# A change to a kernel

A Trainium2 kernel in Tile. Each change is traced through the code before it is run; then its result is given, and at the end why.

## The inputs

From the reference program:

~~~python
kernel_name = 'mk_seq_postln_d1_jaxref_r8_93a8d7'
~~~

The reference program's inputs, by name, type and shape:

~~~text
L0_attn_hidden_states: float32 [2, 512, 512]
L0_attn_Wq: float32 [512, 4096]
L0_attn_bq: float32 [4096]
L0_attn_Wk: float32 [512, 1024]
L0_attn_bk: float32 [1024]
L0_attn_Wv: float32 [512, 1024]
L0_attn_bv: float32 [1024]
L0_attn_Wo: float32 [4096, 512]
L0_attn_bo: float32 [512]
L0_ffn_W_base: float32 [512, 512]
L0_ffn_b_base: float32 [512]
L0_ffn_lora_A: float32 [16, 8, 512]
L0_ffn_lora_B: float32 [16, 512, 8]
L0_ffn_router_W: float32 [16, 512]
L0_ffn_router_b: float32 [16]
L0_ffn_domain_prior: float32 [16]
L0_ffn_active: int32 [4]
~~~

## The kernel

This version passes the check below. Parts that the changes do not touch are left out, as marked.

~~~python
from contextlib import ExitStack
import concourse.bass as bass
import concourse.tile as tile
from concourse import mybir
from concourse.bass import ds, ts
from concourse.masks import make_identity
from concourse._compat import with_exitstack
F32 = mybir.dt.float32
I32 = mybir.dt.int32
AF = mybir.ActivationFunctionType
ALU = mybir.AluOpType
AX = mybir.AxisListType
P = 128
H = 32
G = 8
R = H // G
D = 128
HALF = D // 2
THETA = 10000.0
MASKED = -3.0e38
LN_EPS = 1e-5
PRIOR_EPS = 1e-12
SCALING = 2.0
# ... lines 24 to 46 left out
):
    nc = tc.nc
    B, S, HID = x.shape
    NT = B * S // P
    TPB = S // P
    KC = HID // P
    E_TOT, RK, _ = lora_A.shape
    O = W_base.shape[0]
    OC = O // P
    EA = active.shape[0]
    EAR = EA * RK
    NU = G * B
    BJ = O // P
    BLK = 32
    QB = P // BLK
    UNIT = S // BLK
    VG = 2
    VN = VG * D
    SCALE = 1.0 / float(D) ** 0.5
    xf = x.flatten_outer_dims()
    outf = out.flatten_outer_dims()
    const = ctx.enter_context(tc.tile_pool(name="const", bufs=1))
    wow = ctx.enter_context(tc.tile_pool(name="wow", bufs=2))
    work = ctx.enter_context(tc.tile_pool(name="work", bufs=2))
    small = ctx.enter_context(tc.tile_pool(name="small", bufs=8))
    ps_q = ctx.enter_context(tc.tile_pool(name="ps_q", bufs=1, space=bass.MemoryType.PSUM))
    ps_k = ctx.enter_context(tc.tile_pool(name="ps_k", bufs=1, space=bass.MemoryType.PSUM))
    ps_sc = ctx.enter_context(tc.tile_pool(name="ps_sc", bufs=2, space=bass.MemoryType.PSUM))
    ps_ctx = ctx.enter_context(tc.tile_pool(name="ps_ctx", bufs=1, space=bass.MemoryType.PSUM))
    ps_wo = ctx.enter_context(tc.tile_pool(name="ps_wo", bufs=1, space=bass.MemoryType.PSUM))
    dram = ctx.enter_context(tc.tile_pool(name="dram", bufs=2, space=bass.MemoryType.DRAM))
    x_sb = const.tile([P, NT, HID], F32, name="x_sb")
    rope_sb = const.tile([P, 2, S], F32, name="rope_sb")
    bqkT = const.tile([P, H + G], F32, name="bqkT")
    arT = const.tile([P, KC, EAR + EA], F32, name="arT")
    bmT = const.tile([EAR + 1, O], F32, name="bmT")
    lp_bc = const.tile([P, EA], F32, name="lp_bc")
    ident = const.tile([P, P], F32, name="ident")
    maskw = const.tile([P, S], F32, name="maskw")
    eps_sb = const.tile([P, 1], F32, name="eps_sb")
    zt = [const.tile([P, QB, TPB - 1 + par, QB, BLK], F32, name=f"zt_{par}") for par in range(2)]
    proj_stack = ExitStack()
    proj = proj_stack.enter_context(tc.tile_pool(name="proj", bufs=1))
    wts = proj_stack.enter_context(tc.tile_pool(name="wts", bufs=2))
    xT = proj.tile([P, KC, B * S], F32, name="xT")
    xs = proj.tile([P, B, 4, KC // 2, S // 2], F32, name="xs")
    setup_stack = ExitStack()
    setup = setup_stack.enter_context(tc.tile_pool(name="setup", bufs=1))
    wqk = {}
    wos = {}
    wvs = {}
    def load_k(g):
        wk_g = wts.tile([P, KC, D], F32, tag="wk_g", name=f"wk_{g}")
        nc.sync.dma_start(out=wk_g, in_=Wk[:, ts(g, D)].rearrange("(c p) n -> p c n", p=P))
        wqk["k", g] = wk_g
    def load_q(g, k):
        wq_g = wts.tile([P, KC, 2 * D], F32, tag="wq_g", name=f"wq_{g}_{k}", bufs=3)
        lo = (g * R + 2 * k) * D
        nc.sync.dma_start(out=wq_g, in_=Wq[:, lo : lo + 2 * D].rearrange("(c p) n -> p c n", p=P))
        wqk["q", g, k] = wq_g
    def load_wo(g, key=None):
        wo_g = wow.tile([P, R, HID], F32, tag="wo_g", name=f"wo_{key or g}")
        nc.sync.dma_start(out=wo_g, in_=Wo[ts(g, R * D), :].rearrange("(r p) n -> p r n", p=P))
        wos[key or g] = wo_g
    def load_wv(gg):
        wv_g = wts.tile([P, KC, VN], F32, tag="wv_g", name=f"wv_{gg}", bufs=1)
        nc.sync.dma_start(out=wv_g, in_=Wv[:, ts(gg, VN)].rearrange("(c p) n -> p c n", p=P))
        bv_g = wts.tile([P, VN], F32, tag="bv_g", name=f"bv_{gg}")
        nc.sync.dma_start(out=bv_g, in_=bv[ts(gg, VN)].partition_broadcast(P))
        wvs[gg] = wv_g, bv_g
    def load_x(t, n):
        nc.sync.dma_start(
            out=x_sb[:, t : t + n, :], in_=xf[t * P : (t + n) * P, :].rearrange("(t p) n -> p t n", p=P))
    make_identity(nc, ident)
    nc.gpsimd.memset(maskw, 0.0)
    tri = setup.tile([P, QB, BLK], F32, name="tri")
# ... lines 123 to 132 left out
    bqk = setup.tile([H + G, D], F32, name="bqk")
# ... lines 134 to 145 left out
    bo_bc = setup.tile([P, HID], F32, name="bo_bc")
# ... lines 147 to 150 left out
    act_e = setup.tile([EA, 1], I32, name="act_e")
    act_er = setup.tile([EAR, 1], I32, name="act_er")
    act_p = setup.tile([P, EA], I32, name="act_p")
# ... lines 154 to 158 left out
    lane = setup.tile([P, 1], I32, name="lane")
    nc.gpsimd.iota(lane, pattern=[[0, 1]], base=0, channel_multiplier=1)
    a_act = setup.tile([EAR, HID], F32, name="a_act")
    r_act = setup.tile([EA, HID], F32, name="r_act")
    rb_act = setup.tile([EA, 1], F32, name="rb_act")
    pr_act = setup.tile([EA, 1], F32, name="pr_act")
    b_act = setup.tile([P, EA, BJ * RK], F32, name="b_act")
    def gather_experts():
        def non_negative(idx, n, m, name):
            lift = setup.tile([n, m], I32, name=f"lift_{name}")
            nc.vector.tensor_scalar(lift, idx, 0.0, float(E_TOT), ALU.is_lt, ALU.mult)
            full = setup.tile([n, m], I32, name=f"full_{name}")
            nc.vector.tensor_tensor(full, idx, lift, ALU.add)
            return full
# ... lines 173 to 175 left out
        rank = setup.tile([EAR, 1], I32, name="rank")
        nc.vector.tensor_single_scalar(rank, lane[:EAR, :], RK - 1, op=ALU.bitwise_and)
        idx_a = setup.tile([EAR, 1], I32, name="idx_a")
        row_a = setup.tile([EAR, 1], I32, name="row_a")
        nc.vector.tensor_scalar(row_a, full_er, float(RK), None, ALU.mult)
        nc.vector.tensor_tensor(idx_a, row_a, rank, ALU.add)
        row_b = setup.tile([P, EA], I32, name="row_b")
        nc.vector.tensor_scalar(row_b, full_p, float(P), None, ALU.mult)
        idx_b = setup.tile([P, EA], I32, name="idx_b")
        nc.vector.tensor_tensor(idx_b, row_b, lane.to_broadcast([P, EA]), ALU.add)
        def gather(dst, src, idx):
            nc.gpsimd.indirect_dma_start(
                out=dst, out_offset=None, in_=src,
                in_offset=bass.IndirectOffsetOnAxis(ap=idx, axis=0),
            )
# ... lines 191 to 196 left out
    def transpose_token_tile(dst, src, pool, tag, copy):
        tp = pool.tile([P, KC, P], F32, tag=tag, name="tp")
        for c in range(KC):
            nc.tensor.transpose(tp[:, c, :], src[:, ts(c, P)], ident)
        copy(dst, tp)
    b_jar = setup.tile([P, BJ, EA, RK], F32, name="b_jar")
    def lora_weights(step):
        if step == 0:
            ta = ps_wo.tile([P, KC, EAR], F32, tag="wx", name="ta")
# ... lines 206 to 209 left out
        elif step == 1:
            tr = ps_wo.tile([P, KC, EA], F32, tag="wx", name="tr")
# ... lines 212 to 214 left out
        else:
            tbm = ps_wo.tile([EAR, BJ, P], F32, tag="wx", name="tbm")
# ... lines 217 to 220 left out
    def prior_weights(step):
        if step == 0:
            pr_eps = setup.tile([EA, 1], F32, name="pr_eps")
            nc.vector.tensor_scalar(pr_eps, pr_act, PRIOR_EPS, None, ALU.add)
            pr["lp"] = setup.tile([EA, 1], F32, name="lp")
            nc.scalar.activation(pr["lp"], pr_eps, AF.Ln)
        elif step == 1:
            lpb = setup.tile([EA, 1], F32, name="lpb")
            nc.vector.tensor_tensor(lpb, pr["lp"], rb_act, ALU.add)
            ones = setup.tile([EA, P], F32, name="ones")
            nc.vector.memset(ones, 1.0)
            pr["rep"] = setup.tile([EA, P], F32, name="lp_rep")
            nc.vector.tensor_scalar(pr["rep"], ones, lpb, None, ALU.mult)
        else:
            pl = ps_wo.tile([P, EA], F32, tag="wx", name="pl")
# ... lines 236 to 242 left out
    sc = {}
# ... lines 244 to 248 left out
    psc = {}
    ctxT = {}
    pwo = {}
    def unit(u):
        return u // B, u % B
    parts = [(u, i) for u in range(NU) for i in ((2, 3, 0, 1) if u == NU - 1 else range(TPB))]
    def v_mm(gg, t, c, pool, tag):
        if c == 0:
            psq["v", gg, t] = pool.tile([P, VN], F32, tag=tag, name="pv")
        nc.tensor.matmul(
            psq["v", gg, t], lhsT=xT[:, c, ts(t, P)], rhs=wvs[gg][0][:, c, :], start=(c == 0), stop=(c == KC - 1))
    def v_out(gg, t):
        v_sb[gg, t] = work.tile([P, VN], F32, tag="v", name=f"v_{gg}_{t}", bufs=11)
        nc.vector.tensor_tensor(v_sb[gg, t], psq["v", gg, t], wvs[gg][1], ALU.add)
    in_psum = set()
    def proj_mm(key, pool, tag, wt, cols, b, c):
        if c == 0:
            psq[key] = pool.tile([P, S], F32, tag=tag, name="pp")
            in_psum.add(key)
        nc.tensor.matmul(
            psq[key], lhsT=wt[:, c, cols], rhs=xT[:, c, ts(b, S)], start=(c == 0), stop=(c == KC - 1))
    def rope_step(key, bias_col, part, dst):
        q = psq[key]
        lo, hi = slice(0, HALF), slice(HALF, P)
        b_ap = bqkT[:, bias_col : bias_col + 1]
        if part == 0:
            ropes[key] = proj.tile([P, S], F32, tag="t2", name="t2", bufs=2)
        t2 = ropes[key]
        if part == 0:
            nc.vector.scalar_tensor_tensor(
                t2[lo, :], q[hi, :], b_ap[hi, :], rope_sb[hi, 1, :], ALU.add, ALU.mult)
        elif part == 1:
            nc.vector.scalar_tensor_tensor(
                t2[hi, :], q[lo, :], b_ap[lo, :], rope_sb[lo, 1, :], ALU.add, ALU.mult)
        else:
            t1 = proj.tile([P, S], F32, tag="raw0", name="t1", bufs=2) if key in in_psum else q
            nc.vector.scalar_tensor_tensor(t1, q, b_ap, rope_sb[:, 0, :], ALU.add, ALU.mult)
            nc.gpsimd.tensor_tensor(
                dst, t1[:].rearrange("p (n s) -> p n s", s=BLK), t2[:].rearrange("p (n s) -> p n s", s=BLK), ALU.add)
    def k_mm(u, c):
        g, b = unit(u)
        proj_mm(("k", u), ps_k, "k", wqk["k", g], slice(0, D), b, c)
    def k_rope(u, part):
        if part == 0:
            kT[u] = work.tile([P, UNIT, BLK], F32, tag="kT", name=f"kT_{u}")
        rope_step(("k", u), H + unit(u)[0], part, kT[u])
    def q_mm(u, r, c, pool, tag):
        g, b = unit(u)
        proj_mm(("q", u, r), pool, tag, wqk["q", g, r // 2], ts(r % 2, D), b, c)
    CH = KC // 2
    TH = S // 2
    ws = {}
    halves = {}
    def x_sums(b, step):
        b11, b12, b21, b22 = (
            xT[:, CH * k : CH * (k + 1), b * S + a * TH : b * S + (a + 1) * TH] for k in range(2) for a in range(2))
        t1, t2, t3, t4 = (xs[:, b, k] for k in range(4))
        nc.vector.tensor_tensor(
            *((t1, b12, b11), (t2, b22, t1), (t3, b22, b12), (t4, b21, t2))[step], ALU.subtract)
    def w_block(g, k, head, c_half):
        return wqk["q", g, k][:, CH * c_half : CH * (c_half + 1), ts(head, D)]
    def strassen_sums(engine, a11, a12, a21, a22, s1, s2, s4):
        engine.tensor_tensor(s1, a21, a22, ALU.add)
        engine.tensor_tensor(s2, s1, a11, ALU.subtract)
        engine.tensor_tensor(s4, a12, s2, ALU.subtract)
        engine.tensor_tensor(a21, a11, a21, ALU.subtract)
    def w_sums(g, k):
        w = ws[g, k] = proj.tile([P, 3, CH, D], F32, tag=f"ws{k}", name=f"ws_{g}_{k}")
        strassen_sums(
            nc.gpsimd, *(w_block(g, k, h, c) for h in range(2) for c in range(2)), *(w[:, n] for n in range(3)))
    def product(ps, wt, xt, start):
        for c in range(CH):
            nc.tensor.matmul(
                ps, lhsT=wt[:, c, :], rhs=xt[:, c, :], start=start and c == 0, stop=c == CH - 1,
                skip_group_check=True)
    def q_products(u, k, step):
        g, b = unit(u)
        key = u, k
        w = ws[g, k]
        x1, x2 = (xT[:, CH * c : CH * (c + 1), ts(b, S)] for c in range(2))
        if step == 1:
            halves[key] = {"qx": ps_q.tile([P, TH], F32, tag="qx", name="qx")}
            product(halves[key]["qx"], w_block(g, k, 0, 0), x1[:, :, :TH], True)
        elif step == 2:
            halves[key]["qy"] = ps_q.tile([P, TH], F32, tag="qy", name="qy")
            product(halves[key]["qy"], w_block(g, k, 0, 1), x2[:, :, :TH], True)
        elif step == 6:
            product(halves[key]["qx"], w[:, 1], xs[:, b, 1], False)
        elif step == 5:
            product(halves[key]["qy"], w[:, 0], xs[:, b, 0], True)
        elif step == 7:
            product(halves[key]["qx"], w_block(g, k, 1, 0), xs[:, b, 2], False)
        elif step == 4:
            product(halves[key]["qx"], w_block(g, k, 1, 1), xs[:, b, 3], False)
        else:
            product(halves[key]["qy"], w[:, 2], x2[:, :, TH:], False)
    def q_copy(u, k, name):
        if name == "c21":
            nc.scalar.copy(psq["q", u, 2 * k + 1][:, :TH], halves[u, k]["qx"])
            return
        part = halves[u, k][name] = proj.tile([P, TH], F32, tag=name, name=name)
        nc.scalar.copy(part, halves[u, k]["qx"])
    def q_sum(u, k, step):
        key = u, k
        z = halves[key]
        if step == 0:
            psq["q", u, 2 * k] = proj.tile([P, S], F32, tag="raw0", name="q0", bufs=2)
            nc.vector.tensor_tensor(psq["q", u, 2 * k][:, :TH], z["qy"], z["p1"], ALU.add)
        elif step == 2:
            psq["q", u, 2 * k + 1] = proj.tile([P, S], F32, tag="raw1", name="q1")
            nc.vector.tensor_tensor(psq["q", u, 2 * k + 1][:, TH:], z["qy"], z["u3"], ALU.add)
        else:
            nc.vector.tensor_tensor(psq["q", u, 2 * k][:, TH:], z["qy"], z["u2"], ALU.add)
    def q_rope(u, r, part):
        if u not in qT:
            qT[u] = work.tile([P, UNIT, R, BLK], F32, tag="qT", name=f"qT_{u}")
        rope_step(("q", u, r), unit(u)[0] * R + r, part, qT[u][:, :, r, :])
    def width(s):
        p, n = divmod(s, QB)
        return p, n, (parts[p][1] * QB + n + 1) * BLK
    def score(s):
        p, n, w = width(s)
        u, i = parts[p]
        sc[s] = ps_sc.tile([P, S], F32, tag="sc", name="sc")
        nc.tensor.matmul(
            sc[s][:, :w], lhsT=qT[u][:, i * QB + n].rearrange("p r s -> p (r s)"),
            rhs=kT[u][:].rearrange("p n s -> p (n s)")[:, :w], start=True, stop=True)
    def masked_max(s):
        w = width(s)[2]
        nmax[s] = small.tile([P, 1], F32, tag="nmax", name="nmax")
        nc.vector.tensor_tensor_reduce(
            sc[s][:, :w], sc[s][:, :w], maskw[:, S - w :], -SCALE, -MASKED, ALU.add, ALU.min, nmax[s])
    def exponentials(s):
        w = width(s)[2]
        ptile[s] = work.tile([P, S], F32, tag="p", name=f"p_{s}", bufs=4)
        rden[s] = small.tile([P, 1], F32, tag="den", name="den")
        nc.scalar.activation(
            ptile[s][:, :w], sc[s][:, :w], AF.Exp, bias=nmax[s], scale=-1.0, accum_out=rden[s])
    def reciprocals(s):
        nc.vector.reciprocal(rden[s], rden[s])
    def normalise(s):
        w = width(s)[2]
        nc.scalar.activation(ptile[s][:, :w], ptile[s][:, :w], AF.Copy, scale=rden[s])
    def blocks_transposed(s):
        p, n, w = width(s)
        i = parts[p][1]
        z, last = zt[i % 2], TPB - 2 + i % 2
        if i:
            nc.vector.transpose(
                z[:, :, last - i : last, n, :].rearrange("p q j s -> p j q s"), ptile[s][:, : i * P])
        nc.vector.transpose(z[:, : n + 1, last, n, :], ptile[s][:, i * P : w])
    def blocks_out(p):
        i = parts[p][1]
        z, last = zt[i % 2], TPB - 2 + i % 2
        db[p] = dram.tile([QB, BLK, R, (i + 1) * P], F32, tag=f"db{i}", name=f"db_{p}")
        for r in range(R):
            nc.sync.dma_start(
                out=db[p][:, :, r, :].rearrange("q t x -> t q x"),
                in_=z[ts(r, BLK), :, last - i : last + 1].rearrange("t q j n s -> t q (j n s)"))
    def blocks_in(p):
        i = parts[p][1]
        pT[p] = work.tile([P, R, (TPB - 1 + i % 2) * P], F32, tag=f"pT{i % 2}", name=f"pT_{p}", bufs=1)
        nc.sync.dma_start(out=pT[p][:, :, : (i + 1) * P], in_=db[p][:].rearrange("q t r x -> (q t) r x"))
    def weigh(p, j):
        u, i = parts[p]
        g, b = unit(u)
        if j == 0:
            psc[p] = ps_ctx.tile([P, R, P], F32, tag="ctx", name="pc")
        nc.tensor.matmul(
            psc[p], lhsT=v_sb[g // VG, b * TPB + j][:, ts(g % VG, D)], rhs=pT[p][:, :, ts(j, P)],
            start=(j == 0), stop=(j == i))
    def context_out(p):
        ctxT[p] = work.tile([P, R, P], F32, tag="ctxT", name=f"ctxT_{p}", bufs=3)
        nc.scalar.copy(ctxT[p], psc[p])
    NHALF = HID // 2
    wt = {}
    cs = {}
    pw = {}
    def wo_block(g, c_half, n_half):
        return wos[g][:, CH * c_half : CH * (c_half + 1), ts(n_half, NHALF)]
    def wo_sums(g, step):
        if step == 0:
            wt[g] = wow.tile([P, 3, CH, NHALF], F32, tag="wt", name=f"wt_{g}", bufs=1)
        t1, t2, t4 = (wt[g][:, n] for n in range(3))
        b11, b12, b21, b22 = (wo_block(g, c_half, n_half) for c_half in range(2) for n_half in range(2))
        nc.vector.tensor_tensor(
            *((t1, b12, b11), (t2, b22, t1), (b12, b22, b12), (t4, b21, t2))[step], ALU.subtract)
    def ctx_block(k, head, c_half):
        return ctxT[2 * k + head][:, CH * c_half : CH * (c_half + 1), :]
    def ctx_sums(k):
        c = cs[k] = work.tile([P, 3, CH, P], F32, tag="cs", name=f"cs_{k}", bufs=1)
        strassen_sums(
            nc.gpsimd, *(ctx_block(k, h, c_half) for h in range(2) for c_half in range(2)), *(c[:, n] for n in range(3)))
    def wo_products(k, step):
        g = unit(parts[2 * k][0])[0]
        if step == 0:
            pw[k, "x"] = ps_wo.tile([P, NHALF], F32, tag="wx", name="wx")
            product(pw[k, "x"], ctx_block(k, 0, 0), wo_block(g, 0, 0), True)
        elif step == 1:
            pw[k, "y"] = ps_wo.tile([P, NHALF], F32, tag="wy", name="wy")
            product(pw[k, "y"], ctx_block(k, 0, 1), wo_block(g, 1, 0), True)
        elif step == 2:
            product(pw[k, "x"], cs[k][:, 1], wt[g][:, 1], False)
        elif step == 3:
            product(pw[k, "y"], cs[k][:, 0], wt[g][:, 0], True)
        elif step == 4:
            product(pw[k, "x"], ctx_block(k, 1, 0), wo_block(g, 0, 1), False)
        elif step == 6:
            product(pw[k, "x"], ctx_block(k, 1, 1), wt[g][:, 2], False)
        elif step == 7:
            product(pw[k, "y"], cs[k][:, 2], wo_block(g, 1, 1), False)
    def wo_add(k, bank, head, n_half):
        u, i = parts[2 * k + head]
        into = x_sb[:, unit(u)[1] * TPB + i, ts(n_half, NHALF)]
        nc.vector.tensor_tensor(into, pw[k, bank], into, ALU.add)
    def wo_adds(k, step):
        for bank, head, n_half in {
            1: (("x", 0, 0),), 2: (("y", 0, 0),), 3: (("x", 0, 1),), 4: (("y", 1, 1),),
            5: (("x", 1, 1),), 7: (("x", 1, 0),), 8: (("y", 0, 1),),
        }.get(step, ()):
            wo_add(k, bank, head, n_half)
    def wo_mm(p, r):
        u, i = parts[p]
        if r == 0:
            pwo[p] = ps_wo.tile([P, HID], F32, tag=("wx", "wy")[p % 2], name="po")
        nc.tensor.matmul(
            pwo[p], lhsT=ctxT[p][:, r, :], rhs=wos["last"][:, r, :], start=(r == 0), stop=(r == R - 1))
    def wo_out(p):
        u, i = parts[p]
        t = unit(u)[1] * TPB + i
        nc.vector.tensor_tensor(x_sb[:, t, :], pwo[p], x_sb[:, t, :], ALU.add)
    class Norm:
        def __init__(self, pool, n, name):
            self.mv = pool.tile([P, n, 2], F32, name=f"mv_{name}")
            self.rstd = pool.tile([P, n], F32, name=f"rstd_{name}")
            self.pool = pool
        def stats(self, i, src):
            st = self.pool.tile([P, 6], F32, tag="st", name="st", bufs=2)
            nc.vector.bn_stats(st, src)
            nc.vector.bn_aggr(self.mv[:, i, :], st)
        def root(self, lo, hi):
            nc.scalar.activation(self.rstd[:, lo:hi], self.mv[:, lo:hi, 1], AF.Sqrt, bias=eps_sb)
            nc.vector.reciprocal(self.rstd[:, lo:hi], self.rstd[:, lo:hi])
        def apply(self, i, src):
            nc.vector.tensor_scalar(
                src, src, self.mv[:, i, 0:1], self.rstd[:, i : i + 1], ALU.subtract, ALU.mult)
    class Ffn:
        def __init__(self, name, tiles, pool):
            self.name, self.pool, self.n = name, pool, len(tiles)
            self.where = tiles
            self.tiles = [x_sb[:, t, :] for t in tiles]
            self.norm1 = Norm(pool, self.n, f"a{name}")
            self.norm2 = Norm(pool, self.n, f"f{name}")
            self.xT, self.py, self.y = {}, {}, {}
        def own(self, shape, name):
            return self.pool.tile(shape, F32, name=f"{name}_{self.name}")
        def centre(self, i):
            self.norm1.apply(i, self.tiles[i])
        def transpose(self, i, pool, tag):
            self.xT[i] = self.pool.tile([P, KC, P], F32, tag=f"x1T{self.where[i] % TPB}", name=f"x1T_{self.where[i]}")
            transpose_token_tile(self.xT[i], self.tiles[i], pool, tag, nc.scalar.copy)
        def route(self, i):
            if i == 0:
                self.zl = ps_k.tile([P, self.n, EAR + EA], F32, tag="k", name="zl")
            for c in range(KC):
                nc.tensor.matmul(
                    self.zl[:, i, :], lhsT=self.xT[i][:, c, :], rhs=arT[:, c, :],
                    start=(c == 0), stop=(c == KC - 1))
        def logits(self):
            n = self.n
            self.lg = self.own([P, n, EA], "lg")
            lp_all = lp_bc.unsqueeze(1).to_broadcast([P, n, EA])
            nc.vector.tensor_tensor(self.lg, self.zl[:, :, EAR:], lp_all, ALU.add)
            nmx = self.own([P, n], "nmx")
            nc.vector.tensor_reduce(nmx, self.lg, AX.X, ALU.max, negate=True)
            nc.vector.tensor_tensor(
                self.lg, self.lg, nmx.unsqueeze(2).to_broadcast([P, n, EA]), ALU.add)
        def alphas(self):
            n = self.n
            al = self.own([P, n, EA], "al")
            nc.scalar.activation(al, self.lg, AF.Exp)
            sm = self.own([P, n], "sm")
            nc.vector.tensor_reduce(sm, al, AX.X, ALU.add)
            nc.vector.reciprocal(sm, sm)
            nc.vector.tensor_scalar(sm, sm, SCALING, None, ALU.mult)
            nc.vector.tensor_tensor(al, al, sm.unsqueeze(2).to_broadcast([P, n, EA]), ALU.mult)
            self.zs = self.own([P, n, EA, RK], "zs")
            for i in range(n):
                nc.vector.tensor_tensor(
                    self.zs[:, i],
                    self.zl[:, i, :EAR].rearrange("p (a r) -> p a r", r=RK),
                    al[:, i, :].unsqueeze(2).to_broadcast([P, EA, RK]),
                    ALU.mult,
                )
        def low_rank(self):
            self.zT = self.own([EAR + 1, self.n, P], "zT")
            nc.gpsimd.memset(self.zT[EAR:, :, :], 1.0)
            tz = ps_k.tile([EAR, self.n, P], F32, tag="k", name="tz")
            for i in range(self.n):
                nc.tensor.transpose(tz[:, i, :], self.zs[:, i].rearrange("p a r -> p (a r)"), ident)
            nc.vector.tensor_copy(self.zT[:EAR], tz)
        def base(self, i, c, pool, tag):
            if c == 0:
                self.py[i] = pool.tile([P, O], F32, tag=tag, name="py")
            nc.tensor.matmul(
                self.py[i], lhsT=self.xT[i][:, c, :], rhs=wbT[:, c, :], start=(c == 0), stop=False)
        def finish(self, i):
            nc.tensor.matmul(self.py[i], lhsT=self.zT[:, i, :], rhs=bmT, start=False, stop=True)
            t = self.where[i]
            self.y[i] = self.pool.tile([P, O], F32, tag=f"y{t % TPB}", name=f"y_{t}")
            nc.vector.tensor_tensor(self.y[i], self.py[i], self.tiles[i], ALU.add)
            self.norm2.stats(i, self.y[i])
        def store(self, i):
            self.norm2.apply(i, self.y[i])
            nc.sync.dma_start(out=outf[ts(self.where[i], P), :], in_=self.y[i])
    NP = len(parts)
    T_END = QB * NP
    T_BEGIN = -8
    LAG_CTX = 12
    LAG_WO = 21
    LAST = QB * (NP - TPB)
    extra = {}
    def put(slot, f):
        extra.setdefault(slot, []).append(f)
    copies = (nc.vector.tensor_copy, nc.scalar.copy)
    def v_tile(gg, t, pool, tag):
        for c in range(KC):
            v_mm(gg, t, c, pool, tag)
    put(T_BEGIN, gather_experts)
    for n, gg, t in [(2 * t - 1, 0, TPB + t) for t in range(TPB)] + [(2 * t + 11, 1, t) for t in range(3)]:
        put(n, lambda gg=gg, t=t: v_tile(gg, t, ps_wo, "wx"))
        put(n + 1, lambda gg=gg, t=t: v_out(gg, t))
    for n in range(TPB):
        put(n, lambda n=n: x_sums(0, n))
        put(n + 12, lambda n=n: x_sums(1, n))
    for k in range(3):
        put(-4 + k, lambda k=k: prior_weights(k))
        put(12 + 2 * k, lambda k=k: lora_weights(k))
    put(1, lambda: load_q(1, 1))
    put(6, lambda: load_wv(1))
    put(9, lambda: load_wo(1))
    for t in range(NT):
        put(2 + t, lambda t=t: nc.gpsimd.tensor_tensor(x_sb[:, t, :], x_sb[:, t, :], bo_bc, ALU.add))
    for g in range(1, G):
        for k in range(R // 2):
            put(2 * UNIT * (g - 1) + 8 * k - 2, lambda g=g, k=k: w_sums(g, k))
    for g in range(2, G):
        put(2 * UNIT * (g - 1) - 24, lambda g=g: (load_q(g, 0), load_k(g)))
        put(2 * UNIT * (g - 1) - 1, lambda g=g: load_q(g, 1))
        put(2 * UNIT * (g - 2) + 54, lambda g=g: load_wo(g))
    put(2 * UNIT * (G - 2) + 54, lambda: load_wo(G - 1, "last"))
    for gg in range(2, G // VG):
        put(4 * UNIT * (gg - 1) + 30, lambda gg=gg: load_wv(gg))
    for g in range(G):
        for k in range(4):
            put(2 * UNIT * g + LAG_WO - 1 + k, lambda g=g, k=k: wo_sums(g, k))
    def plain_wo(T):
        p, step = divmod(T - LAST - LAG_WO, 2)
        return (p + NP - TPB, step) if 0 <= p < TPB else None
    def slot(T):
        uq, step = divmod(T + 24, UNIT)
        kq, step = divmod(step, 8)
        now = B <= uq < NU
        if now and step != 7 and step != 4:
            q_products(uq, kq, {0: 2, 1: 6, 2: 5, 3: 7, 5: 4, 6: 3}[step])
# ... lines 614 to 626 left out
        if new_v and l in (7, 8, 11, 12):
            for c in range(2):
                v_mm(gv, tv, 2 * (l in (8, 12)) + c, ps_k, "k")
        kw, sw = divmod(T - LAG_WO, 8)
        products = 0 <= kw < LAST // 8
        if products:
            wo_products(kw, sw)
        plain = plain_wo(T)
        if plain:
            p, step_o = plain
            wo_mm(p, 2 * step_o)
            wo_mm(p, 2 * step_o + 1)
# ... lines 639 to 643 left out
        if now and step in (0, 2, 4, 6):
# ... lines 645 to 657 left out
        if now and step in (1, 5, 7):
# ... lines 659 to 689 left out
    tb = ps_sc.tile([P, H + G], F32, tag="sc", name="tb")
# ... lines 691 to 702 left out
            v_tile(0, r - 1, ps_wo, "wx")
            v_out(0, r - 1)
    v_tile(0, R - 1, ps_wo, "wx")
# ... lines 706 to 708 left out
    T_SETUP = 20
    for T in range(T_BEGIN, T_SETUP):
        slot(T)
    setup_stack.close()
    T_PROJ = T_END - 19
    for T in range(T_SETUP, T_PROJ):
        slot(T)
    proj_stack.close()
    ffn_pool = ctx.enter_context(tc.tile_pool(name="ffn", bufs=1))
    wb_sb = ffn_pool.tile([P, OC, HID], F32, name="wb_sb")
    nc.sync.dma_start(out=wb_sb, in_=W_base.rearrange("(c p) n -> p c n", p=P))
    wbT = ffn_pool.tile([P, KC, O], F32, name="wbT")
    order = [i for u, i in parts if u == NU - 1]
    f0 = Ffn("0", list(range(TPB)), ffn_pool)
    fa = Ffn("1a", [TPB + i for i in order[:2]], ffn_pool)
    fb = Ffn("1b", [TPB + i for i in order[2:]], ffn_pool)
    E = T_END
    for c in range(OC):
        put(T_PROJ + 2 + c, lambda c=c: transpose_token_tile(wbT[:, :, ts(c, P)], wb_sb[:, c, :], ps_k, "k", nc.scalar.copy))
    for k in range(TPB):
        put(E + (-2, -1, 5, 5)[k], lambda k=k: f0.norm1.stats(k, f0.tiles[k]))
    put(E + 6, lambda: f0.norm1.root(0, TPB))
    for k in range(TPB):
        put(E + 6 + k // 2, lambda k=k: f0.centre(k))
        put(E + 8 + k // 2, lambda k=k: f0.transpose(k, ps_q, ("qx", "qy")[k % 2]))
        put(E + 10, lambda k=k: f0.route(k))
    put(E + 10, f0.logits)
    put(E + 11, f0.alphas)
    banks = ((ps_sc, "sc"), (ps_sc, "sc"), (ps_q, "qx"), (ps_q, "qy"))
    for n, k in enumerate(order):
        for c in range(KC):
            put(E + 11 + 2 * n + c // 2, lambda n=n, k=k, c=c: f0.base(k, c, *banks[n]))
    put(E + 14, f0.low_rank)
    for n, k in enumerate(order):
        put(E + (15, 15, 17, 18)[n], lambda k=k: f0.finish(k))
    for k in range(2):
        put(E + 7 + 2 * k, lambda k=k: fa.norm1.stats(k, fa.tiles[k]))
        put(E + 11 + 2 * k, lambda k=k: fb.norm1.stats(k, fb.tiles[k]))
        put(E + 12, lambda k=k: fa.centre(k))
        put(E + 15, lambda k=k: fa.transpose(k, ps_ctx, "ctx"))
        put(E + 16, lambda k=k: fa.route(k))
    put(E + 11, lambda: fa.norm1.root(0, 2))
    put(E + 16, fa.logits)
    for T in range(T_PROJ, E + 19):
        slot(T)
    fb.norm1.root(0, 2)
    fa.alphas()
    for k in range(2):
        fb.centre(k)
    for k in range(2):
        for c in range(KC):
            fa.base(k, c, ps_sc, "sc")
    f0.norm2.root(0, TPB)
    for k in range(TPB):
        f0.store(k)
    for k in range(2):
        fb.transpose(k, ps_wo, ("wx", "wy")[k])
    fa.low_rank()
    for k in range(2):
        fb.route(k)
    fb.logits()
    fb.alphas()
    fb.base(0, 0, ps_q, "qx")
    for k in range(2):
        fa.finish(k)
    for c in range(1, KC):
        fb.base(0, c, ps_q, "qx")
    fa.norm2.root(0, 2)
    for k in range(2):
        fa.store(k)
    fb.low_rank()
    fb.base(1, 0, ps_q, "qy")
    fb.finish(0)
    for c in range(1, KC):
        fb.base(1, c, ps_q, "qy")
    fb.norm2.root(0, 1)
    fb.store(0)
    fb.finish(1)
    fb.norm2.root(1, 2)
    fb.store(1)
_INS = [
# ... lines 790 to 793 left out
_OUTS = [((2, 512, 512), 'float32')]
def _rope_tables(S):
    import numpy as np
    half = np.arange(HALF, dtype=np.float32) / np.float32(HALF)
    inv_freq = np.float32(1.0) / np.float32(THETA) ** half
    ang = (np.arange(S, dtype=np.float32)[None, :] * inv_freq[:, None]).astype(np.float32)
    cos = np.cos(ang.astype(np.float64))
    sin = np.sin(ang.astype(np.float64))
    c = np.concatenate([cos, cos])
    s = np.concatenate([sin, -sin])
    q = 1.0 / np.sqrt(D)
    return np.ascontiguousarray(np.stack([c * q, s * q, c, s], axis=1).astype(np.float32))
def kernel(**inputs):
# ... lines 807 to 815 left out
    for name, a in given:
        arrays[f"in_{name}_dram"] = a
        args.append(nc.dram_tensor(f"in_{name}_dram", a.shape, _mybir.dt.from_np(a.dtype), kind="ExternalInput").ap())
    for i, (shape, dtype) in enumerate(_OUTS):
        dt = _mybir.dt.from_np(_np.dtype(dtype))
        args.append(nc.dram_tensor(f"out_{i}_dram", shape, dt, kind="ExternalOutput").ap())
# ... lines 822 to 827 left out
~~~

## The check

Each version is built for the chip and then run in the instruction-level simulator with its race detector on. The run must end, and the outputs must be finite and agree with the reference within bounds. A version can fail by a data race, a semaphore race, a deadlock, NaN or inf, wrong values, a read of memory that it has not written, or a refusal by the build. The simulator fills memory that was never written with NaN and refuses most reads of bytes that still belong to an earlier tile. Tile gives a tile its slot at its first write; tiles of one tag take their slots in the order in which the code first writes them, while other ready work may be reordered; a deadlock over slots is found when the kernel is built.

## Change 1, to the kernel above

~~~diff
--- before.py
+++ after.py
@@ -63,6 +63,16 @@
     VG = 2
     VN = VG * D
     SCALE = 1.0 / float(D) ** 0.5
+    MIXED = NU - 2 * B
+    units = [divmod(u, B) for u in range(MIXED)] + [(g, b) for b in range(B) for g in range(G - 2, G)]
+    sets = list(range(G - 2)) + [g for b in range(B) for g in range(G - 2, G)]
+    NSETS = len(sets)
+    def unit(u):
+        return units[u]
+    def set_of(u):
+        return u // B if u < MIXED else MIXED // B + u - MIXED
+    def set_units(n):
+        return [u for u in range(NU) if set_of(u) == n]
     xf = x.flatten_outer_dims()
     outf = out.flatten_outer_dims()
     const = ctx.enter_context(tc.tile_pool(name="const", bufs=1))
@@ -99,15 +109,15 @@
         wk_g = wts.tile([P, KC, D], F32, tag="wk_g", name=f"wk_{g}")
         nc.sync.dma_start(out=wk_g, in_=Wk[:, ts(g, D)].rearrange("(c p) n -> p c n", p=P))
         wqk["k", g] = wk_g
-    def load_q(g, k):
-        wq_g = wts.tile([P, KC, 2 * D], F32, tag="wq_g", name=f"wq_{g}_{k}", bufs=3)
-        lo = (g * R + 2 * k) * D
+    def load_q(n, k):
+        wq_g = wts.tile([P, KC, 2 * D], F32, tag="wq_g", name=f"wq_{n}_{k}", bufs=3)
+        lo = (sets[n] * R + 2 * k) * D
         nc.sync.dma_start(out=wq_g, in_=Wq[:, lo : lo + 2 * D].rearrange("(c p) n -> p c n", p=P))
-        wqk["q", g, k] = wq_g
-    def load_wo(g, key=None):
-        wo_g = wow.tile([P, R, HID], F32, tag="wo_g", name=f"wo_{key or g}")
-        nc.sync.dma_start(out=wo_g, in_=Wo[ts(g, R * D), :].rearrange("(r p) n -> p r n", p=P))
-        wos[key or g] = wo_g
+        wqk["q", n, k] = wq_g
+    def load_wo(n):
+        wo_g = wow.tile([P, R, HID], F32, tag="wo_g", name=f"wo_{n}")
+        nc.sync.dma_start(out=wo_g, in_=Wo[ts(sets[n], R * D), :].rearrange("(r p) n -> p r n", p=P))
+        wos[n] = wo_g
     def load_wv(gg):
         wv_g = wts.tile([P, KC, VN], F32, tag="wv_g", name=f"wv_{gg}", bufs=1)
         nc.sync.dma_start(out=wv_g, in_=Wv[:, ts(gg, VN)].rearrange("(c p) n -> p c n", p=P))
@@ -249,8 +259,6 @@
     psc = {}
     ctxT = {}
     pwo = {}
-    def unit(u):
-        return u // B, u % B
     parts = [(u, i) for u in range(NU) for i in ((2, 3, 0, 1) if u == NU - 1 else range(TPB))]
     def v_mm(gg, t, c, pool, tag):
         if c == 0:
@@ -294,7 +302,7 @@
         rope_step(("k", u), H + unit(u)[0], part, kT[u])
     def q_mm(u, r, c, pool, tag):
         g, b = unit(u)
-        proj_mm(("q", u, r), pool, tag, wqk["q", g, r // 2], ts(r % 2, D), b, c)
+        proj_mm(("q", u, r), pool, tag, wqk["q", set_of(u), r // 2], ts(r % 2, D), b, c)
     CH = KC // 2
     TH = S // 2
     ws = {}
@@ -305,41 +313,41 @@
         t1, t2, t3, t4 = (xs[:, b, k] for k in range(4))
         nc.vector.tensor_tensor(
             *((t1, b12, b11), (t2, b22, t1), (t3, b22, b12), (t4, b21, t2))[step], ALU.subtract)
-    def w_block(g, k, head, c_half):
-        return wqk["q", g, k][:, CH * c_half : CH * (c_half + 1), ts(head, D)]
+    def w_block(n, k, head, c_half):
+        return wqk["q", n, k][:, CH * c_half : CH * (c_half + 1), ts(head, D)]
     def strassen_sums(engine, a11, a12, a21, a22, s1, s2, s4):
         engine.tensor_tensor(s1, a21, a22, ALU.add)
         engine.tensor_tensor(s2, s1, a11, ALU.subtract)
         engine.tensor_tensor(s4, a12, s2, ALU.subtract)
         engine.tensor_tensor(a21, a11, a21, ALU.subtract)
-    def w_sums(g, k):
-        w = ws[g, k] = proj.tile([P, 3, CH, D], F32, tag=f"ws{k}", name=f"ws_{g}_{k}")
+    def w_sums(n, k):
+        w = ws[n, k] = proj.tile([P, 3, CH, D], F32, tag=f"ws{k}", name=f"ws_{n}_{k}")
         strassen_sums(
-            nc.gpsimd, *(w_block(g, k, h, c) for h in range(2) for c in range(2)), *(w[:, n] for n in range(3)))
+            nc.gpsimd, *(w_block(n, k, h, c) for h in range(2) for c in range(2)), *(w[:, m] for m in range(3)))
     def product(ps, wt, xt, start):
         for c in range(CH):
             nc.tensor.matmul(
                 ps, lhsT=wt[:, c, :], rhs=xt[:, c, :], start=start and c == 0, stop=c == CH - 1,
                 skip_group_check=True)
     def q_products(u, k, step):
-        g, b = unit(u)
+        n, b = set_of(u), unit(u)[1]
         key = u, k
-        w = ws[g, k]
+        w = ws[n, k]
         x1, x2 = (xT[:, CH * c : CH * (c + 1), ts(b, S)] for c in range(2))
         if step == 1:
             halves[key] = {"qx": ps_q.tile([P, TH], F32, tag="qx", name="qx")}
-            product(halves[key]["qx"], w_block(g, k, 0, 0), x1[:, :, :TH], True)
+            product(halves[key]["qx"], w_block(n, k, 0, 0), x1[:, :, :TH], True)
         elif step == 2:
             halves[key]["qy"] = ps_q.tile([P, TH], F32, tag="qy", name="qy")
-            product(halves[key]["qy"], w_block(g, k, 0, 1), x2[:, :, :TH], True)
+            product(halves[key]["qy"], w_block(n, k, 0, 1), x2[:, :, :TH], True)
         elif step == 6:
             product(halves[key]["qx"], w[:, 1], xs[:, b, 1], False)
         elif step == 5:
             product(halves[key]["qy"], w[:, 0], xs[:, b, 0], True)
         elif step == 7:
-            product(halves[key]["qx"], w_block(g, k, 1, 0), xs[:, b, 2], False)
+            product(halves[key]["qx"], w_block(n, k, 1, 0), xs[:, b, 2], False)
         elif step == 4:
-            product(halves[key]["qx"], w_block(g, k, 1, 1), xs[:, b, 3], False)
+            product(halves[key]["qx"], w_block(n, k, 1, 1), xs[:, b, 3], False)
         else:
             product(halves[key]["qy"], w[:, 2], x2[:, :, TH:], False)
     def q_copy(u, k, name):
@@ -424,13 +432,13 @@
     wt = {}
     cs = {}
     pw = {}
-    def wo_block(g, c_half, n_half):
-        return wos[g][:, CH * c_half : CH * (c_half + 1), ts(n_half, NHALF)]
-    def wo_sums(g, step):
+    def wo_block(n, c_half, n_half):
+        return wos[n][:, CH * c_half : CH * (c_half + 1), ts(n_half, NHALF)]
+    def wo_sums(n, step):
         if step == 0:
-            wt[g] = wow.tile([P, 3, CH, NHALF], F32, tag="wt", name=f"wt_{g}", bufs=1)
-        t1, t2, t4 = (wt[g][:, n] for n in range(3))
-        b11, b12, b21, b22 = (wo_block(g, c_half, n_half) for c_half in range(2) for n_half in range(2))
+            wt[n] = wow.tile([P, 3, CH, NHALF], F32, tag="wt", name=f"wt_{n}", bufs=1)
+        t1, t2, t4 = (wt[n][:, m] for m in range(3))
+        b11, b12, b21, b22 = (wo_block(n, c_half, n_half) for c_half in range(2) for n_half in range(2))
         nc.vector.tensor_tensor(
             *((t1, b12, b11), (t2, b22, t1), (b12, b22, b12), (t4, b21, t2))[step], ALU.subtract)
     def ctx_block(k, head, c_half):
@@ -440,23 +448,23 @@
         strassen_sums(
             nc.gpsimd, *(ctx_block(k, h, c_half) for h in range(2) for c_half in range(2)), *(c[:, n] for n in range(3)))
     def wo_products(k, step):
-        g = unit(parts[2 * k][0])[0]
+        n = set_of(parts[2 * k][0])
         if step == 0:
             pw[k, "x"] = ps_wo.tile([P, NHALF], F32, tag="wx", name="wx")
-            product(pw[k, "x"], ctx_block(k, 0, 0), wo_block(g, 0, 0), True)
+            product(pw[k, "x"], ctx_block(k, 0, 0), wo_block(n, 0, 0), True)
         elif step == 1:
             pw[k, "y"] = ps_wo.tile([P, NHALF], F32, tag="wy", name="wy")
-            product(pw[k, "y"], ctx_block(k, 0, 1), wo_block(g, 1, 0), True)
+            product(pw[k, "y"], ctx_block(k, 0, 1), wo_block(n, 1, 0), True)
         elif step == 2:
-            product(pw[k, "x"], cs[k][:, 1], wt[g][:, 1], False)
+            product(pw[k, "x"], cs[k][:, 1], wt[n][:, 1], False)
         elif step == 3:
-            product(pw[k, "y"], cs[k][:, 0], wt[g][:, 0], True)
+            product(pw[k, "y"], cs[k][:, 0], wt[n][:, 0], True)
         elif step == 4:
-            product(pw[k, "x"], ctx_block(k, 1, 0), wo_block(g, 0, 1), False)
+            product(pw[k, "x"], ctx_block(k, 1, 0), wo_block(n, 0, 1), False)
         elif step == 6:
-            product(pw[k, "x"], ctx_block(k, 1, 1), wt[g][:, 2], False)
+            product(pw[k, "x"], ctx_block(k, 1, 1), wt[n][:, 2], False)
         elif step == 7:
-            product(pw[k, "y"], cs[k][:, 2], wo_block(g, 1, 1), False)
+            product(pw[k, "y"], cs[k][:, 2], wo_block(n, 1, 1), False)
     def wo_add(k, bank, head, n_half):
         u, i = parts[2 * k + head]
         into = x_sb[:, unit(u)[1] * TPB + i, ts(n_half, NHALF)]
@@ -472,7 +480,7 @@
         if r == 0:
             pwo[p] = ps_wo.tile([P, HID], F32, tag=("wx", "wy")[p % 2], name="po")
         nc.tensor.matmul(
-            pwo[p], lhsT=ctxT[p][:, r, :], rhs=wos["last"][:, r, :], start=(r == 0), stop=(r == R - 1))
+            pwo[p], lhsT=ctxT[p][:, r, :], rhs=wos[set_of(u)][:, r, :], start=(r == 0), stop=(r == R - 1))
     def wo_out(p):
         u, i = parts[p]
         t = unit(u)[1] * TPB + i
@@ -489,12 +497,13 @@
         def root(self, lo, hi):
             nc.scalar.activation(self.rstd[:, lo:hi], self.mv[:, lo:hi, 1], AF.Sqrt, bias=eps_sb)
             nc.vector.reciprocal(self.rstd[:, lo:hi], self.rstd[:, lo:hi])
-        def apply(self, i, src):
+        def apply(self, i, dst, src=None):
             nc.vector.tensor_scalar(
-                src, src, self.mv[:, i, 0:1], self.rstd[:, i : i + 1], ALU.subtract, ALU.mult)
+                dst, dst if src is None else src, self.mv[:, i, 0:1], self.rstd[:, i : i + 1], ALU.subtract, ALU.mult)
     class Ffn:
-        def __init__(self, name, tiles, pool):
+        def __init__(self, name, tiles, pool, small_bank):
             self.name, self.pool, self.n = name, pool, len(tiles)
+            self.small_bank = small_bank
             self.where = tiles
             self.tiles = [x_sb[:, t, :] for t in tiles]
             self.norm1 = Norm(pool, self.n, f"a{name}")
@@ -509,7 +518,7 @@
             transpose_token_tile(self.xT[i], self.tiles[i], pool, tag, nc.scalar.copy)
         def route(self, i):
             if i == 0:
-                self.zl = ps_k.tile([P, self.n, EAR + EA], F32, tag="k", name="zl")
+                self.zl = self.small_bank[0].tile([P, self.n, EAR + EA], F32, tag=self.small_bank[1], name="zl")
             for c in range(KC):
                 nc.tensor.matmul(
                     self.zl[:, i, :], lhsT=self.xT[i][:, c, :], rhs=arT[:, c, :],
@@ -540,10 +549,11 @@
                     al[:, i, :].unsqueeze(2).to_broadcast([P, EA, RK]),
                     ALU.mult,
                 )
-        def low_rank(self):
+        def ones(self):
             self.zT = self.own([EAR + 1, self.n, P], "zT")
             nc.gpsimd.memset(self.zT[EAR:, :, :], 1.0)
-            tz = ps_k.tile([EAR, self.n, P], F32, tag="k", name="tz")
+        def low_rank(self):
+            tz = self.small_bank[0].tile([EAR, self.n, P], F32, tag=self.small_bank[1], name="tz")
             for i in range(self.n):
                 nc.tensor.transpose(tz[:, i, :], self.zs[:, i].rearrange("p a r -> p (a r)"), ident)
             nc.vector.tensor_copy(self.zT[:EAR], tz)
@@ -558,15 +568,22 @@
             self.y[i] = self.pool.tile([P, O], F32, tag=f"y{t % TPB}", name=f"y_{t}")
             nc.vector.tensor_tensor(self.y[i], self.py[i], self.tiles[i], ALU.add)
             self.norm2.stats(i, self.y[i])
-        def store(self, i):
-            self.norm2.apply(i, self.y[i])
+        def residual(self, i):
+            nc.tensor.matmul(self.py[i], lhsT=ident, rhs=self.tiles[i], start=False, stop=False)
+        def finish_in_bank(self, i):
+            t = self.where[i]
+            self.y[i] = self.pool.tile([P, O], F32, tag=f"y{t % TPB}", name=f"y_{t}")
+            nc.tensor.matmul(self.py[i], lhsT=self.zT[:, i, :], rhs=bmT, start=False, stop=True)
+            self.norm2.stats(i, self.py[i])
+        def store(self, i, src=None):
+            self.norm2.apply(i, self.y[i], src)
             nc.sync.dma_start(out=outf[ts(self.where[i], P), :], in_=self.y[i])
     NP = len(parts)
     T_END = QB * NP
     T_BEGIN = -8
     LAG_CTX = 12
     LAG_WO = 21
-    LAST = QB * (NP - TPB)
+    LAST = QB * TPB * (NU - 2)
     extra = {}
     def put(slot, f):
         extra.setdefault(slot, []).append(f)
@@ -589,22 +606,33 @@
     put(9, lambda: load_wo(1))
     for t in range(NT):
         put(2 + t, lambda t=t: nc.gpsimd.tensor_tensor(x_sb[:, t, :], x_sb[:, t, :], bo_bc, ALU.add))
-    for g in range(1, G):
-        for k in range(R // 2):
-            put(2 * UNIT * (g - 1) + 8 * k - 2, lambda g=g, k=k: w_sums(g, k))
+    def q_from(u, k):
+        return UNIT * u - 25 + 8 * k
+    pairs = [(n, k) for n in range(NSETS) for k in range(R // 2)]
+    for m, (n, k) in enumerate(pairs):
+        if n:
+            put(q_from(set_units(n)[0], k) - 9, lambda n=n, k=k: w_sums(n, k))
+        if m > 3:
+            before, k_before = pairs[m - 3]
+            put(q_from(set_units(before)[-1], k_before) + 8, lambda n=n, k=k: load_q(n, k))
     for g in range(2, G):
-        put(2 * UNIT * (g - 1) - 24, lambda g=g: (load_q(g, 0), load_k(g)))
-        put(2 * UNIT * (g - 1) - 1, lambda g=g: load_q(g, 1))
-        put(2 * UNIT * (g - 2) + 54, lambda g=g: load_wo(g))
-    put(2 * UNIT * (G - 2) + 54, lambda: load_wo(G - 1, "last"))
+        put(2 * UNIT * (g - 1) - 24, lambda g=g: load_k(g))
     for gg in range(2, G // VG):
         put(4 * UNIT * (gg - 1) + 30, lambda gg=gg: load_wv(gg))
-    for g in range(G):
+    def wo_from(u):
+        return UNIT * u + LAG_WO
+    for n in range(2, NSETS):
+        put(wo_from(set_units(n - 2)[-1] + 1) + 1, lambda n=n: load_wo(n))
+    for n in range(NSETS - 2):
         for k in range(4):
-            put(2 * UNIT * g + LAG_WO - 1 + k, lambda g=g, k=k: wo_sums(g, k))
-    def plain_wo(T):
-        p, step = divmod(T - LAST - LAG_WO, 2)
-        return (p + NP - TPB, step) if 0 <= p < TPB else None
+            put(wo_from(set_units(n)[0]) - 1 + k, lambda n=n, k=k: wo_sums(n, k))
+    plain_at = {}
+    free = LAST + LAG_WO + 1
+    for p in range(NP - 2 * TPB, NP):
+        free = max(free, QB * p + LAG_CTX + parts[p][1] + 2)
+        for step in range(2):
+            plain_at[free + step] = p, step
+        free += 2
     def slot(T):
         uq, step = divmod(T + 24, UNIT)
         kq, step = divmod(step, 8)
@@ -631,7 +659,7 @@
         products = 0 <= kw < LAST // 8
         if products:
             wo_products(kw, sw)
-        plain = plain_wo(T)
+        plain = plain_at.get(T)
         if plain:
             p, step_o = plain
             wo_mm(p, 2 * step_o)
@@ -719,73 +747,83 @@
     nc.sync.dma_start(out=wb_sb, in_=W_base.rearrange("(c p) n -> p c n", p=P))
     wbT = ffn_pool.tile([P, KC, O], F32, name="wbT")
     order = [i for u, i in parts if u == NU - 1]
-    f0 = Ffn("0", list(range(TPB)), ffn_pool)
-    fa = Ffn("1a", [TPB + i for i in order[:2]], ffn_pool)
-    fb = Ffn("1b", [TPB + i for i in order[2:]], ffn_pool)
+    K_BANK, WX, WY = (ps_k, "k"), (ps_wo, "wx"), (ps_wo, "wy")
+    QX, QY, SC = (ps_q, "qx"), (ps_q, "qy"), (ps_sc, "sc")
+    f0 = [Ffn(f"0{n}", [2 * n, 2 * n + 1], ffn_pool, K_BANK) for n in range(2)]
+    fa = Ffn("1a", [TPB + i for i in order[:2]], ffn_pool, K_BANK)
+    fb = Ffn("1b", [TPB + order[2]], ffn_pool, WX)
+    fc = Ffn("1c", [TPB + order[3]], ffn_pool, WY)
+    for f in (*f0, fa, fb, fc):
+        f.ones()
     E = T_END
+    A = LAST + LAG_WO
     for c in range(OC):
-        put(T_PROJ + 2 + c, lambda c=c: transpose_token_tile(wbT[:, :, ts(c, P)], wb_sb[:, c, :], ps_k, "k", nc.scalar.copy))
-    for k in range(TPB):
-        put(E + (-2, -1, 5, 5)[k], lambda k=k: f0.norm1.stats(k, f0.tiles[k]))
-    put(E + 6, lambda: f0.norm1.root(0, TPB))
-    for k in range(TPB):
-        put(E + 6 + k // 2, lambda k=k: f0.centre(k))
-        put(E + 8 + k // 2, lambda k=k: f0.transpose(k, ps_q, ("qx", "qy")[k % 2]))
-        put(E + 10, lambda k=k: f0.route(k))
-    put(E + 10, f0.logits)
-    put(E + 11, f0.alphas)
-    banks = ((ps_sc, "sc"), (ps_sc, "sc"), (ps_q, "qx"), (ps_q, "qy"))
-    for n, k in enumerate(order):
-        for c in range(KC):
-            put(E + 11 + 2 * n + c // 2, lambda n=n, k=k, c=c: f0.base(k, c, *banks[n]))
-    put(E + 14, f0.low_rank)
-    for n, k in enumerate(order):
-        put(E + (15, 15, 17, 18)[n], lambda k=k: f0.finish(k))
+        put(T_PROJ + 5 + c, lambda c=c: transpose_token_tile(wbT[:, :, ts(c, P)], wb_sb[:, c, :], ps_k, "k", nc.scalar.copy))
+    for n, f in enumerate(f0):
+        for k in range(2):
+            put(A + (-7, -6, 0, 0)[2 * n + k], lambda f=f, k=k: f.norm1.stats(k, f.tiles[k]))
+            put(A + 1 + n, lambda f=f, k=k: f.centre(k))
+            put(A + 3 + n, lambda f=f, k=k: f.transpose(k, *(QX, QY)[k]))
+    put(A + 1, lambda: [f.norm1.root(0, 2) for f in f0])
+    for n, f in enumerate(f0):
+        at = A + 5 + n * 8
+        for k in range(2):
+            put(at, lambda f=f, k=k: f.route(k))
+        put(at, f.logits)
+        put(at + 1, f.alphas)
+        for k in range(2):
+            for c in range(KC):
+                put(at + 1 + 2 * k + c // 2, lambda f=f, k=k, c=c: f.base(k, c, *(QX, QY)[k]))
+        put(at + 3, f.low_rank)
+        for k in range(2):
+            put(at + 5, lambda f=f, k=k: f.finish(k))
+        put(at + 6, lambda f=f: f.norm2.root(0, 2))
+        for k in range(2):
+            put(at + 6, lambda f=f, k=k: f.store(k))
     for k in range(2):
-        put(E + 7 + 2 * k, lambda k=k: fa.norm1.stats(k, fa.tiles[k]))
-        put(E + 11 + 2 * k, lambda k=k: fb.norm1.stats(k, fb.tiles[k]))
-        put(E + 12, lambda k=k: fa.centre(k))
-        put(E + 15, lambda k=k: fa.transpose(k, ps_ctx, "ctx"))
-        put(E + 16, lambda k=k: fa.route(k))
-    put(E + 11, lambda: fa.norm1.root(0, 2))
-    put(E + 16, fa.logits)
-    for T in range(T_PROJ, E + 19):
+        put((E + 2, E + 7)[k], lambda k=k: fa.norm1.stats(k, fa.tiles[k]))
+        put(E + 7, lambda k=k: fa.centre(k)) if k else put(E + 7, lambda: (fa.norm1.root(0, 2), fa.centre(0)))
+        put(E + 9, lambda k=k: fa.transpose(k, *SC))
+        put(E + 10, lambda k=k: fa.route(k))
+    put(E + 10, fa.logits)
+    put(E + 11, fa.alphas)
+    put(E + 9, lambda: (fb.norm1.stats(0, fb.tiles[0]), fb.norm1.root(0, 1), fb.centre(0)))
+    put(E + 11, lambda: fb.transpose(0, *QX))
+    for T in range(T_PROJ, E + 13):
         slot(T)
-    fb.norm1.root(0, 2)
-    fa.alphas()
-    for k in range(2):
-        fb.centre(k)
-    for k in range(2):
-        for c in range(KC):
-            fa.base(k, c, ps_sc, "sc")
-    f0.norm2.root(0, TPB)
-    for k in range(TPB):
-        f0.store(k)
-    for k in range(2):
-        fb.transpose(k, ps_wo, ("wx", "wy")[k])
-    fa.low_rank()
-    for k in range(2):
-        fb.route(k)
+    for c in range(KC):
+        fa.base(0, c, *SC)
+    fc.norm1.stats(0, fc.tiles[0])
+    fc.norm1.root(0, 1)
+    fc.centre(0)
+    fb.route(0)
     fb.logits()
     fb.alphas()
-    fb.base(0, 0, ps_q, "qx")
-    for k in range(2):
-        fa.finish(k)
-    for c in range(1, KC):
-        fb.base(0, c, ps_q, "qx")
+    fa.low_rank()
+    for c in range(KC):
+        fa.base(1, c, *SC)
+    fc.transpose(0, *QY)
+    fb.low_rank()
+    fa.finish(0)
+    fa.finish(1)
+    fc.route(0)
+    fc.logits()
+    fc.alphas()
     fa.norm2.root(0, 2)
-    for k in range(2):
-        fa.store(k)
-    fb.low_rank()
-    fb.base(1, 0, ps_q, "qy")
+    fa.store(0)
+    fa.store(1)
+    for c in range(KC):
+        fb.base(0, c, *QX)
     fb.finish(0)
-    for c in range(1, KC):
-        fb.base(1, c, ps_q, "qy")
+    fc.low_rank()
+    for c in range(KC):
+        fc.base(0, c, *QY)
+    fc.residual(0)
     fb.norm2.root(0, 1)
     fb.store(0)
-    fb.finish(1)
-    fb.norm2.root(1, 2)
-    fb.store(1)
+    fc.finish_in_bank(0)
+    fc.norm2.root(0, 1)
+    fc.store(0, fc.py[0])
 _INS = [
     'L0_attn_hidden_states', 'L0_attn_Wq', 'L0_attn_bq', 'L0_attn_Wk', 'L0_attn_bk', 'L0_attn_Wv',
     'L0_attn_bv', 'L0_attn_Wo', 'L0_attn_bo', 'L0_ffn_W_base', 'L0_ffn_b_base', 'L0_ffn_lora_A',
~~~

### Trace

1. The diff, hunk by hunk.
 - Unit table: `units`, `sets`, `set_of` and `set_units` reorder the last four units.
 - `load_q`, `load_wo`: keyed by set n, in tags wq_g (3 bufs) and wo_g (2).
 - Old `unit` removed. `q_mm`, `w_sums`, `q_products`, `wo_sums`, `wo_products` and `wo_mm` take set keys.
 - `Norm.apply` gains a separate src. `Ffn` gains `small_bank`, `ones`, `residual` and `finish_in_bank`.
 - `LAST` becomes `QB * TPB * (NU - 2)`. Load and sum slots are recomputed. `plain_at` replaces `plain_wo`.
 - Tail: f0 becomes two Ffns, then fa, fb, fc; banks qx, qy, sc, k, wx, wy; new slots for stats, root, centre, transpose, route, base and finish.

2. Unit table. With B=2, S=512: NU=16, UNIT=16, TPB=4, QB=4, NP=64, T_END=256. MIXED=12, so u=0..11 keep (u//2, u%2), and 12..15 become (6,0), (7,0), (6,1), (7,1). `sets` = 0..5,6,7,6,7 and NSETS=10. `set_of(12..15)` = 6..9, matching `sets`. Biases use `unit(u)[0]`, the true g, and xT/xs use `unit(u)[1]`, the true b. Every index agrees.

3. Does a Q weight arrive before its reader, and is its slot free?
 - First trip: (2,0) has m=4, before=(0,1), so its load is at 16-25+8+8=7 and `w_sums(2,0)` is at 30.
 - Middle: (6,1) loads at 159 and is summed at 166.
 - Last: (9,1) has before=(8,0), so it loads at 207 and is summed at 214, ahead of its first product at 223.
 - A pair's products run from q_from to q_from+7, and the load that reuses its slot is at q_from+8.
 - Sets 8 and 9 are fresh copies, so the in-place `a21` change made for sets 6 and 7 does not reach them. This closes on the printed slots.

4. K and V. `load_k(7)` stays at 168. Unit 13 now needs it one unit sooner than unit 14 did, and two wk_g slots hold 6 and 7 together. The slot of `k_mm` lies in the left-out part of `slot`. V group 3 covers g=6 and 7 for all eight tiles; tiles 4..7 are now read at units 14 and 15, no earlier than before.

5. Wo. `load_wo(2)` is at 54, `load_wo(8)` at wo_from(13)+1=230 and `load_wo(9)` at 246. Set 6 is last read by k=25, step 7, T=228; set 7 by k=27 at 244. Both loads follow those reads. `wt_7` is first written at 228, after wt_6's last read at 227. Is a set used plainly also put through `wo_sums`? No: `range(NSETS - 2)` stops at 7, so wos[8] and wos[9] stay raw, as `wo_mm` wants.

6. Plain parts. LAST=224, so products end with kw=27 (T=244) and the last add falls at 245. `plain_at`: p=56 at 246,247; 57 at 248; 58 at 250; 59 at 253; 60 at 256; 61 at 261; 62 at 263,264; 63 at 267,268. The loop runs through E+12=268, so p=63 is covered. wx takes even p from 246 and wy odd p from 248, after the product reads of those banks. The guard on `ctx_sums` is in the left-out part of `slot`.

7. Tail banks. f0[0] transposes at 248 into qx/qy, base runs 251..254, finish 255. f0[1] transposes at 249, bases from 259, after the adds that free qx and qy. The k bank takes zl at 250, tz at 253, zl at 258, tz at 261, and fa's zl at 266. fb and fc use wx and wy after p=62 and p=63. x1T2 and x1T3 are rewritten for fa at 265, after f0[1]'s last read at 262. These lifetimes follow one another.

8. Statistics. A=245. f0[0] takes stats at 238 and 239, after k=26's last add at 237. f0[1] takes them at 245, beside k=27's last add; the old code had the same spacing, 261 against an add at 261. Whether the add precedes the stats inside one slot is in the left-out part of `slot`.

9. Is rstd written before `centre` reads it? `Norm.apply` reads `self.rstd[:, i : i + 1]`. Its only writers are in `root`: `nc.scalar.activation(self.rstd[:, lo:hi], ...)` and the reciprocal. The puts, in code order:
 - inside the loop over f0, `put(A + 1 + n, lambda f=f, k=k: f.centre(k))`: n=0 gives slot 246 for k=0 and k=1; n=1 gives slot 247;
 - after the loop, `put(A + 1, lambda: [f.norm1.root(0, 2) for f in f0])`: slot 246.

 `put` is `extra.setdefault(slot, []).append(f)`, so `extra[246]` holds, behind `load_wo(9)`, f0[0].centre(0), f0[0].centre(1), then the root call. The consuming loop is among the left-out lines of `slot`; a list built by append and walked forward calls both centres first.

10. Does anything else fill f0[0]'s rstd earlier? The tile is made in `Norm.__init__` with `pool.tile([P, n], F32, name=f"rstd_{name}")`, with no memset. `f.ones()` writes zT only. No other root call for f0[0].norm1 is printed. Can dependency tracking reverse the pair? No: traced as read then write, the pair becomes a write-after-read, which holds the root behind the centre. The `tensor_scalar` therefore takes its second per-partition scalar from bytes that this tile has never written, in a pool placed where proj lived. The old code put the root at E+6 ahead of the centre puts of that slot, so there the append order was right. fa avoids the hazard with the tuple `(fa.norm1.root(0, 2), fa.centre(0))`, fb likewise; f0[1] centres one slot later, at 247.

11. Closing chain. `fc.residual` adds ident.T @ x into py with start=False after base has set the bits, then the bmT matmul stops the group. `bn_stats` and `apply` each read a single PSUM tensor input on VectorE, which the Trainium skill's PSUM page permits, and y is written to SBUF. `store(0, fc.py[0])` uses stats of the same bank, so nothing breaks here.

12. Weighing. The reordering, loads, banks and plain slots hold on the printed lines. The one fault found is in slot 246, where f0[0]'s centre reads rstd before root's first write. It follows from append order and holds on every schedule. NaN or wrong values in output tiles 0 and 1 would only be the consequence; the read itself should be refused first. The forecast is a failure on a read of unwritten memory.

Verdict before the run: it reads memory that it has not written, or goes out of bounds (chance of passing: 5 in 100).

### Result

The version read memory that it had not written, or went out of bounds.

~~~text
RuntimeError: Attempt to read data for sbuf tensor rstd_a00_6117 (id: 1279) accessed memory that's potentially conflicting with
  - xs_102 (line 102, id: 18)
~~~

## Trying a fix

Step 9 found it: `rstd_a00_6117` is f0[0]'s tile, read in slot 246 before its root writes it; `xs_102` held those bytes. Root must be put first. Step 10 wrongly clears fa: in slot E+7, `root(0, 2)` precedes `stats(1)`; that order is mended too.

~~~diff
--- before.py
+++ after.py
@@ -760,4 +760,5 @@
     for c in range(OC):
         put(T_PROJ + 5 + c, lambda c=c: transpose_token_tile(wbT[:, :, ts(c, P)], wb_sb[:, c, :], ps_k, "k", nc.scalar.copy))
+    put(A + 1, lambda: [f.norm1.root(0, 2) for f in f0])
     for n, f in enumerate(f0):
         for k in range(2):
@@ -765,5 +766,4 @@
             put(A + 1 + n, lambda f=f, k=k: f.centre(k))
             put(A + 3 + n, lambda f=f, k=k: f.transpose(k, *(QX, QY)[k]))
-    put(A + 1, lambda: [f.norm1.root(0, 2) for f in f0])
     for n, f in enumerate(f0):
         at = A + 5 + n * 8
@@ -783,5 +783,7 @@
     for k in range(2):
         put((E + 2, E + 7)[k], lambda k=k: fa.norm1.stats(k, fa.tiles[k]))
-        put(E + 7, lambda k=k: fa.centre(k)) if k else put(E + 7, lambda: (fa.norm1.root(0, 2), fa.centre(0)))
+    put(E + 7, lambda: fa.norm1.root(0, 2))
+    for k in range(2):
+        put(E + 7, lambda k=k: fa.centre(k))
         put(E + 9, lambda k=k: fa.transpose(k, *SC))
         put(E + 10, lambda k=k: fa.route(k))
~~~

Slot 246 now runs the root before both f0[0] centres, and all f0 statistics lie in slots up to 245. Slot E+7 runs fa's second statistics, its root, then both centres. No tile or bank is added. The remaining risk is a fault that the refused read hid, such as the order of adds and statistics in the left-out part of `slot`, or the tail's bank lifetimes; a pass is likely. Chance of passing: 85 in 100.

The patched version passed the check.

The run confirms that the refused read is gone; the `E + 7` hunk was not tested alone, and the patched version was not run on a chip. "Step 10 wrongly clears fa" overstates: the step spoke of rstd, for which the tuple's order is right; the fault is in mv. The patch cures both orders, keeps every slot and gives up no part of the change. The printed fb and fc calls keep statistics, root, centre.

## Why change 1 failed

The rule, that the simulator refuses most reads of bytes that still belong to an earlier tile, comes from the check's description. Before the change, root for fa stood at E+11, in a later slot than its statistics at E+7 and E+9, so their append order did not matter.

The same rule covers `mv`: a root over several tiles must follow the statistics of each one (not reached in the failing run).

A chip would be harmed by the code's own order: tiles 0 and 1 would be scaled by leftover bytes (not run).

The trace in hindsight. The forecast was right, by the true cause. Step 9 decided it. Step 10 closed off another writer and a reordering, and its "in a pool placed where proj lived" is borne out by the message.

Step 3's "This closes on the printed slots" claims too much: the call of `q_products` with step 1, a pair's first product, is in the left-out part of `slot`.

Step 10's "fa avoids the hazard with the tuple" holds for rstd alone. The trace missed that this tuple's root reads mv of tile 1 before its statistics, both in slot 263; step 12's "The one fault found" therefore leaves one out. The patched version has that mended.

The left-out part of `slot` bears on steps 3, 4, 6 and 8, and on step 9's forward walk of the list, which the result supports. The patched version's pass settles the remaining doubts for the simulator only.

To carry over. When work is appended to per-slot lists and several calls share a slot, write out each list in append order and check that every producer (stats, then root) stands before its consumer (root, then centre), for each tile the call covers.
